# A change to a kernel

A Trainium2 kernel in raw Bass. Each change is traced through the code before it is run; then its result is given, and at the end why.

## The inputs

From the reference program:

~~~python
kernel_name = 'mk_perceiver_d2_seqx_r4_0e658d'
~~~

The reference program's inputs, by name, type and shape:

~~~text
x: float32 [16, 64, 256]
ctx_1024: float32 [16, 1024, 256]
mask_Bx1xSxS2_ik1: int32 [16, 1, 64, 1024]
L0_xattn_Wq: float32 [256, 256]
L0_xattn_bq: float32 [256]
L0_xattn_Wk: float32 [256, 256]
L0_xattn_bk: float32 [256]
L0_xattn_Wv: float32 [256, 256]
L0_xattn_bv: float32 [256]
L0_xattn_Wo: float32 [256, 256]
L0_xattn_bo: float32 [256]
L0_attn_w_qkv: float32 [768, 256]
L0_attn_wq_map: float32 [16, 16]
L0_attn_bq_map: float32 [16]
L0_attn_wk_map: float32 [16, 16]
L0_attn_bk_map: float32 [16]
L0_attn_w_out: float32 [256, 256]
L0_ffn_clip_x: float32 [1]
L0_ffn_clip_down: float32 [1]
L0_ffn_w_gate: float32 [704, 256]
L0_ffn_w_up: float32 [704, 256]
L0_ffn_w_down: float32 [256, 704]
L1_xattn_Wq: float32 [256, 256]
L1_xattn_bq: float32 [256]
L1_xattn_Wk: float32 [256, 256]
L1_xattn_bk: float32 [256]
L1_xattn_Wv: float32 [256, 256]
L1_xattn_bv: float32 [256]
L1_xattn_Wo: float32 [256, 256]
L1_xattn_bo: float32 [256]
L1_attn_Wq: float32 [16, 16, 16]
L1_attn_Wk: float32 [16, 16, 16]
L1_attn_Wv: float32 [16, 16, 16]
L1_attn_W_O: float32 [256, 256]
L1_ffn_w_gate: float32 [704, 256]
L1_ffn_w_up: float32 [704, 256]
L1_ffn_w_down: float32 [256, 704]
~~~

## The kernel

This version passes the check below. Parts that the changes do not touch are left out, as marked.

~~~python
from contextlib import ExitStack, contextmanager
import numpy as np
import concourse.bass as bass
from concourse import mybir
ALU = mybir.AluOpType
ACT = mybir.ActivationFunctionType
AX = mybir.AxisListType
F32 = mybir.dt.float32
F32R = mybir.dt.float32r
BF16 = mybir.dt.bfloat16
I32 = mybir.dt.int32
P = 128
B, S, D = 16, 64, 256
CTX = 1024
H, HD = 16, 16
FF = 704
FD = 2 * HD
TILES = B * S // P
KD = D // P
HPC = P // HD
IC = -(-FF // P)
I_LAST = FF - (IC - 1) * P
# ... lines 23 to 28 left out
ROUND = 1.5 * 2.0**23
PAIRS = H // 2
# ... lines 31 to 33 left out
    ident = np.eye(P, dtype=np.float32)
# ... lines 35 to 40 left out
    small = np.concatenate([head_scale, feat_mask, quad_scale, pair_ones], axis=1)
# ... lines 42 to 54 left out
def wait(eng, sem, count):
    if isinstance(count, int) and count <= 0:
        return
    eng.wait_ge(sem, count)
@contextmanager
def semaphores(nc, prefix):
    made = []
    def sem(name):
        made.append(nc.alloc_semaphore(f"{prefix}_{name}"))
        return made[-1]
    yield sem
    nc.clear_and_free_semaphores(made)
    nc.all_engine_barrier()
class Core:
    def __init__(self, nc, ctx, dram):
        self.nc, self.dram = nc, dram
        def sb(name, shape, dt=F32):
            return ctx.enter_context(nc.sbuf_tensor(name, shape, dt))
        self.lat = sb("lat", [P, TILES, D])
        self.xnT = sb("xnT", [P, KD, B * S])
        self.ident = sb("ident", [P, P])
        self.ident_bf = sb("ident_bf", [P, P], BF16)
        self.ones_row = sb("ones_row", [1, P])
        self.small = sb("small", [P, HPC + 4 + 4 + 2 * HD])
        self.causal_kq = sb("causal_kq", [P, P])
        self.causal_add = sb("causal_add", [P, P])
        self.head_scale = self.small[:, 0:HPC]
        self.feat_mask = self.small[:, HPC:HPC + 4]
        self.quad_scale = self.small[:, HPC + 4:HPC + 8]
# ... lines 84 to 92 stand in the diff
        self.stats_ready, self.mv_ready, self.var_ready = sem("stats_ready"), sem("mv_ready"), sem("var_ready")
        self.std_ready, self.rstd_step, self.xn_ready = sem("std_ready"), sem("rstd_step"), sem("xn_ready")
    def on_vector(self, dve):
# ... lines 96 to 109 left out
        for t in range(TILES):
            dve.tensor_scalar(self.xn[:, t, :], self.core.lat[:, t, :], self.mv[:, t, 0:1], self.rstd[:, t:t + 1],
                              ALU.subtract, ALU.mult).then_inc(self.xn_ready, 1)
# ... lines 113 to 203 stand in the diff
        v = sb("v", [P, 2, NCH, D])
        q_high = sb("q_high", [P, 2, KD, 2, 4, S], F32R)
        q_low = sb("q_low", [P, 2, KD, 2, 4, S], F32R)
# ... lines 207 to 212 stand in the diff
        spread = sb("spread", [P, PAIRS, 2 * HD])
        inv_rows = sb("inv_rows", [P, KD, P])
        scaled = sb("scaled", [P, KD, P])
        if masked:
            mask_i = sb("mask_i", [P, 2, CTX], I32)
            mask_add = sb("mask_add", [P, 2, CTX])
# ... lines 219 to 225 stand in the diff
        q_ready = sem("q_ready")
# ... lines 227 to 231 left out
        proj_taken = sem("proj_taken")
        k_high_ready = sem("k_high_ready")
# ... lines 234 to 242 left out
        out_taken = sem("out_taken")
        block = ctx.enter_context(nc.Block())
        def tiles(eng, body):
            body(0, False)
            with eng.Fori(1, TILES - 1) as t:
                body(t, False)
# ... lines 249 to 258 stand in the diff
                if masked:
                    wait(sp, mask_ready, b - 1)
                    for r in range(2):
                        sp.dma_start(mask_i[r * S:(r + 1) * S, c, :], d["mask"][bass.ds(b, 1), :, :].rearrange(
                            "a q s -> (a q) s")).then_inc(mask_loaded[c], 16)
# ... lines 264 to 270 left out
            def body(t, last):
                for c in range(2):
                    b = 2 * t + c
                    if not last:
                        sp.wait_ge(proj_taken, PAIRS * (b + 1))
# ... lines 276 to 285 stand in the diff
                m, half = u // 2, u % 2
                pool.wait_ge(k_high_ready, 8 * b + 2 * (u + 1))
                wait(pool, k_moved[u % 2], 64 * b + 32 * (u // 2))
                for r in range(2):
                    rows = slice(r * S, (r + 1) * S)
                    wait(pool, k_low_ready, 8 * b + 2 * u + r)
                    pool.tensor_tensor(k_low[rows, u % 2, :], k_full[rows, u % 2, :],
                                       k4[rows, c, m, r, half * 512:(half + 1) * 512].bitcast(F32),
                                       ALU.subtract).then_inc(k_low_ready, 1)
# ... lines 295 to 300 stand in the diff
                    shape = [P, KD * 2, 4, S]
                    q = q4[:, :, :, bass.ds(S * b, S)].rearrange("p m r q -> p (m r) q").unsqueeze(2)\
                        .broadcast_to(shape)
# ... lines 304 to 324 left out
            if masked:
# ... lines 326 to 348 stand in the diff
                pe.wait_ge(exp_done, g + 1)
                for x, (ready, taken) in enumerate(((trA_ready, trA_taken), (trB_ready, trB_taken))):
                    wait(pe, taken, g)
                    for n in range(4):
                        tr = pe.transpose(bank[:, TP + x, n * P:(n + 1) * P],
# ... lines 354 to 368 left out
            def inverse_sums(b):
                pe.wait_ge(spread_ready, b + 1)
                for m in range(KD):
                    for j in range(4):
                        mm = pe.matmul(bank[32 * j:32 * j + 32, OB, (2 + m) * P:(3 + m) * P],
# ... lines 374 to 379 stand in the diff
                    transposes(g - 1, (i + 1) % 2)
                if i % 4 == 1 and not (isinstance(g, int) and g == 1):
# ... lines 382 to 386 left out
            def body(t, last):
                for i in range(2 * PAIRS):
# ... lines 389 to 396 left out
                    for half in range(2):
                        for part in (q_high, q_low):
                            mm = pe.matmul(bank[:, SC + 2 * (i % 2) + half, :], part[:, c, m, r, 2 * j:2 * j + 2, :],
                                           k4[:, c, m, r, half * 512:(half + 1) * 512],
                                           start=(part is q_high), stop=(part is q_low))
# ... lines 402 to 420 stand in the diff
                if i % 4 == 0:
                    wait(act, pv_done, 4 * t + i // 4 - 1)
                nc.scalar.activation(probT[:, (i // 4) % 2, 0:4, i % 4, :],
                                     bank[:, TP, :].rearrange("p (n q) -> p n q", q=P), ACT.Copy).then_inc(trA_taken, 1)
# ... lines 425 to 434 left out
            def body(t, last):
                for i in range(2 * PAIRS):
# ... lines 437 to 444 left out
                    source = neg_logit[:, i % 2, :] if masked else \
                        bank[:, SC + 2 * (i % 2):SC + 2 * (i % 2) + 2, :].rearrange("p a n -> p (a n)")
                    nc.scalar.activation(prob[:, i % 2, :], source, ACT.Exp, bias=neg_max[:, i % 2:i % 2 + 1],
# ... lines 448 to 456 stand in the diff
        @block.vector
        def _(dve):
            def take_k(b, u, c):
                m, half = u // 2, u % 2
                dve.wait_ge(proj_taken, PAIRS * b + u + 1)
                if u == 0:
                    wait(dve, scores_ready, PAIRS * (b - 1))
                for r in range(2):
# ... lines 465 to 476 stand in the diff
                if i % 4 == 0:
                    wait(dve, pv_done, 4 * t + i // 4 - 1)
# ... lines 479 to 503 left out
            def body(t, last):
                for i in range(2 * PAIRS):
# ... lines 506 to 512 left out
                    if masked:
                        dve.memset(gate[:, i % 2:i % 2 + 1], 0.0)
                        dve.tensor_tensor_reduce(neg_logit[:, i % 2, :], scores, mask_add[:, c, :], -1.0, BIG,
                                                 ALU.add, ALU.min, neg_max[:, i % 2:i % 2 + 1]).then_inc(max_ready, 1)
                    else:
                        dve.tensor_reduce(neg_max[:, i % 2:i % 2 + 1], scores, AX.X, ALU.max,
# ... lines 519 to 564 stand in the diff
        self.oT = sb("oT", [P, 2, 4, P])
        self.den, self.inv = sb("den", [P, 2, H]), sb("inv", [P, 2, H])
        self.cat = sb("cat", [P, 2, D])
        self.o_ready, self.o_taken = sem("o_ready"), sem("o_taken")
        self.back_ready, self.den_step, self.cat_ready = sem("back_ready"), sem("den_step"), sem("cat_ready")
# ... lines 570 to 601 left out
        for rows, cat in parts:
# ... lines 603 to 605 left out
def linear_attention(core):
    nc, d, bank = core.nc, core.dram, core.bank
    G = 2 * H
    with ExitStack() as ctx:
        def sb(name, shape, dt=F32):
            return ctx.enter_context(nc.sbuf_tensor(f"la_{name}", shape, dt))
        sem = ctx.enter_context(semaphores(nc, "la"))
        ln = LayerNorm(core, sb, sem)
        ho = HeadOutput(core, sb, sem)
        w_qkv, w_out = sb("w_qkv", [P, KD, 3 * D]), sb("w_out", [P, KD, D])
        w_map, b_map = sb("w_map", [P, 2, P]), sb("b_map", [P, G * HD])
        zT = sb("zT", [P, 4, B * S])
        value = sb("value", [P, TILES, H, 2 * HD])
# ... lines 619 to 628 left out
        w_loaded, tr_ready, xnT_ready = sem("w_loaded"), sem("tr_ready"), sem("xnT_ready")
        ones_set, z_ready, z_taken = sem("ones_set"), sem("z_ready"), sem("z_taken")
        v_ready, v_taken = sem("v_ready"), sem("v_taken")
# ... lines 632 to 638 left out
        catt_ready, catT_ready, y_ready, y_taken = (sem("catt_ready"), sem("catT_ready"), sem("y_ready"),
                                                    sem("y_taken"))
        block = ctx.enter_context(nc.Block())
        BP, BFQ, BFK, BO = 4, 5, 6, 7
        @block.sync
        def _(sp):
            sp.dma_start(w_qkv[:, :, :], d["L0_attn_w_qkv"]).then_inc(w_loaded, 16)
            sp.dma_start(w_map[:, 0, :], d["L0_attn_wq_map"]).then_inc(w_loaded, 16)
            sp.dma_start(w_map[:, 1, :], d["L0_attn_wk_map"]).then_inc(w_loaded, 16)
            sp.dma_start(b_map[:, 0:D], d["L0_attn_bq_map"].partition_broadcast(P)).then_inc(w_loaded, 16)
            sp.dma_start(b_map[:, D:2 * D], d["L0_attn_bk_map"].partition_broadcast(P)).then_inc(w_loaded, 16)
            sp.dma_start(w_out[:, :, :], d["L0_attn_w_out"]).then_inc(w_loaded, 16)
# ... lines 651 to 670 left out
        def _(pe):
            for t in range(TILES):
                pe.wait_ge(ln.xn_ready, t + 1)
                for k in range(KD):
                    tr = pe.transpose(bank[:, 2 * (t // 4) + k, (t % 4) * P:(t % 4 + 1) * P],
# ... lines 676 to 698 stand in the diff
                for mc in range(4):
# ... lines 700 to 705 stand in the diff
                    tr = pe.transpose(bank[:, BO, k * P:(k + 1) * P], ho.cat[:, t % 2, k * P:(k + 1) * P],
                                      core.ident[:, :])
                tr.then_inc(catt_ready, 1)
            def output(t):
                pe.wait_ge(catT_ready, t + 1)
                for k in range(KD):
# ... lines 712 to 719 stand in the diff
                if t >= 2:
                    output_transposes(t - 2)
                if t < TILES:
# ... lines 723 to 725 left out
                    for n in range(4):
                        tr = pe.transpose(bank[:, BFK, n * P:(n + 1) * P],
# ... lines 728 to 751 left out
        def _(act):
            ln.on_scalar(act)
            for half in range(2):
                act.wait_ge(tr_ready, 4 * (half + 1))
                for k in range(KD):
                    act.activation(core.xnT[:, k, half * 512:(half + 1) * 512],
                                   bank[:, 2 * half + k, :], ACT.Copy).then_inc(xnT_ready, 1)
# ... lines 759 to 779 stand in the diff
                    act.wait_ge(catt_ready, t - 1)
                    act.activation(catT[:, c, :, :], bank[:, BO, 0:D].rearrange("p (k q) -> p k q", q=P),
                                   ACT.Copy).then_inc(catT_ready, 1)
# ... lines 783 to 852 left out
    nc, d, bank = core.nc, core.dram, core.bank
    HALF = B * S // 2
    with ExitStack() as ctx:
        def sb(name, shape, dt=F32):
            return ctx.enter_context(nc.sbuf_tensor(f"qf_{name}", shape, dt))
        sem = ctx.enter_context(semaphores(nc, "qf"))
        ln = LayerNorm(core, sb, sem)
# ... lines 860 to 882 left out
        w_loaded, clip_loaded = sem("w_loaded"), sem("clip_loaded")
# ... lines 884 to 890 left out
        hr_ready, hi_ready, y_ready, prod_ready, y_taken = (sem("hr_ready"), sem("hi_ready"), sem("y_ready"),
                                                            sem("prod_ready"), sem("y_taken"))
        block = ctx.enter_context(nc.Block())
        rows = [P] * (IC - 1) + [I_LAST]
        @block.sync
        def _(sp):
            for w, name in zip(w_raw[:2], ("gate", "up")):
                src = d[f"L0_ffn_w_{name}"]
                sp.dma_start(w[:, 0:IC - 1, :], src[0:(IC - 1) * P, :].rearrange("(c p) n -> p c n", p=P))\
                    .then_inc(w_loaded, 16)
                sp.dma_start(w[0:I_LAST, IC - 1, :], src[(IC - 1) * P:FF, :]).then_inc(w_loaded, 16)
            sp.dma_start(w_raw[2][:, :, :], d["L0_ffn_w_down"].rearrange("(c p) n -> p c n", p=P))\
                .then_inc(w_loaded, 16)
            sp.dma_start(clip[:, 0:1], d["L0_ffn_clip_x"].partition_broadcast(P)).then_inc(clip_loaded, 16)
            sp.dma_start(clip[:, 1:2], d["L0_ffn_clip_down"].partition_broadcast(P)).then_inc(clip_loaded, 16)
# ... lines 906 to 1101 left out
def causal_attention(core):
    nc, d, bank = core.nc, core.dram, core.bank
    with ExitStack() as ctx:
        def sb(name, shape, dt=F32):
            return ctx.enter_context(nc.sbuf_tensor(f"sa_{name}", shape, dt))
        sem = ctx.enter_context(semaphores(nc, "sa"))
        ln = LayerNorm(core, sb, sem)
# ... lines 1109 to 1114 left out
        value = sb("value", [P, TILES, H, 2 * HD])
# ... lines 1116 to 1118 left out
        probT = sb("probT", [P, 2, 4, 4, P])
# ... lines 1120 to 1122 left out
        w_loaded, ones_set, tr_ready, xnT_ready = sem("w_loaded"), sem("ones_set"), sem("tr_ready"), sem("xnT_ready")
        qk_ready, q_taken, k_taken = sem("qk_ready"), sem("q_taken"), sem("k_taken")
        v_ready, v_taken = sem("v_ready"), sem("v_taken")
# ... lines 1126 to 1128 left out
        pt_ready, pt_taken, y_ready, y_taken = sem("pt_ready"), sem("pt_taken"), sem("y_ready"), sem("y_taken")
        block = ctx.enter_context(nc.Block())
        BO, BB = 6, 7
        @block.sync
        def _(sp):
            for w, name in ((w_q, "Wq"), (w_k, "Wk"), (w_v, "Wv")):
                sp.dma_start(w[:, :, :], d[f"L1_attn_{name}"]).then_inc(w_loaded, 16)
            for c in range(2):
                sp.dma_start(w_o[c * S:(c + 1) * S, :, :], d["L1_attn_W_O"].rearrange("(u s) n -> s u n", s=S))\
                    .then_inc(w_loaded, 16)
# ... lines 1139 to 1187 left out
            def output(t):
                pe.wait_ge(ho.cat_ready, 2 * (t + 1))
                scrambled = cat_pad[:, t % 2, :, :].rearrange("p c (r u) -> p u c r", u=4)
                for u in range(4):
                    mm = pe.matmul(bank[:, BB, 0:D], scrambled[:, u, :, :], w_o[:, u, :],
                                   start=(u == 0), stop=(u == 3))
                mm.then_inc(y_ready, 1)
# ... lines 1195 to 1236 left out
            def exponentials(t):
                act.wait_ge(dist_ready, t + 1)
                if t >= 2:
                    act.wait_ge(pt_ready, 4 * (t - 1))
                act.activation(prob[:, t % 2, :, :], logit[:, t % 2, :, :], ACT.Exp).then_inc(exp_ready, 1)
# ... lines 1242 to 1298 left out
    nc, d, bank = core.nc, core.dram, core.bank
    HF = FF // 2
    with ExitStack() as ctx:
        def sb(name, shape, dt=F32):
            return ctx.enter_context(nc.sbuf_tensor(f"ff_{name}", shape, dt))
        sem = ctx.enter_context(semaphores(nc, "ff"))
        ln = LayerNorm(core, sb, sem)
        w_raw = [sb("w_gate", [P, IC, D]), sb("w_up", [P, IC, D]), sb("w_down", [P, KD, FF])]
        wq = [sb("wq_gate", [P, IC, D]), sb("wq_up", [P, IC, D]), sb("wq_down", [P, KD, FF])]
# ... lines 1308 to 1318 left out
        w_loaded, pad_set, q_step = sem("w_loaded"), sem("pad_set"), sem("q_step")
        xq_ready, wq_ready, tr_ready, xnT_ready = sem("xq_ready"), sem("wq_ready"), sem("tr_ready"), sem("xnT_ready")
        wt_ready, wt_taken = sem("wt_ready"), sem("wt_taken")
        g_ready, u_ready, silu_ready, hid_ready = sem("g_ready"), sem("u_ready"), sem("silu_ready"), sem("hid_ready")
        hq_ready, ht_ready, ht_taken, y_ready, y_taken = (sem("hq_ready"), sem("ht_ready"), sem("ht_taken"),
                                                          sem("y_ready"), sem("y_taken"))
        stored = sem("stored")
        block = ctx.enter_context(nc.Block())
        rows = [P] * (IC - 1) + [I_LAST]
        @block.sync
        def _(sp):
            for w, name in zip(w_raw[:2], ("gate", "up")):
                src = d[f"L1_ffn_w_{name}"]
                sp.dma_start(w[:, 0:IC - 1, :], src[0:(IC - 1) * P, :].rearrange("(c p) n -> p c n", p=P))\
                    .then_inc(w_loaded, 16)
                sp.dma_start(w[0:I_LAST, IC - 1, :], src[(IC - 1) * P:FF, :]).then_inc(w_loaded, 16)
            sp.dma_start(w_raw[2][:, :, :], d["L1_ffn_w_down"].rearrange("(c p) n -> p c n", p=P))\
                .then_inc(w_loaded, 16)
            for t in range(TILES):
                sp.wait_ge(y_taken, t + 1)
                sp.dma_start(out[:, t, :], core.lat[:, t, :]).then_inc(stored, 16)
            sp.wait_ge(stored, 16 * TILES)
        @block.gpsimd
        def _(pool):
            for w in w_raw[:2]:
                pool.memset(w[I_LAST:P, IC - 1, :], 0.0).then_inc(pad_set, 1)
# ... lines 1345 to 1364 left out
            def output(t):
                dve.wait_ge(y_ready, t + 1)
                dve.tensor_tensor(core.lat[:, t, :], bank[:, 7, 0:D], core.lat[:, t, :], ALU.add)\
                    .then_inc(y_taken, 1)
# ... lines 1369 to 1478 left out
def store(core, out):
    nc = core.nc
    with ExitStack() as ctx:
        stored = ctx.enter_context(semaphores(nc, "st"))("stored")
        block = ctx.enter_context(nc.Block())
        @block.sync
        def _(sp):
            sp.dma_start(out, core.lat[:, :, :]).then_inc(stored, 16)
            sp.wait_ge(stored, 16)
STAGES = 6
def cross(core, layer):
# ... lines 1490 to 1498 stand in the diff
        stages = [lambda: cross(core, 0), lambda: linear_attention(core), lambda: int8_ffn(core),
# ... lines 1500 to 1530 left out
    for layer in range(2):
# ... lines 1532 to 1543 left out
    feed, dram = {}, {}
    for name, a in arrays.items():
        feed[f"in_{name}"] = a
        dram[name] = nc.dram_tensor(f"in_{name}", a.shape, mybir.dt.from_np(a.dtype), kind="ExternalInput").ap()
# ... lines 1548 to 1552 left out
~~~

## The check

Each version is built for the chip and then run in the instruction-level simulator with its race detector on. The run must end, and the outputs must be finite and agree with the reference within bounds. A version can fail by a data race, a semaphore race, a deadlock, NaN or inf, wrong values, a read of memory that it has not written, or a refusal by the build. The simulator fills memory that was never written with NaN and refuses most reads of bytes that still belong to an earlier tile.

## Change 1, to the kernel above

~~~diff
--- before.py
+++ after.py
@@ -84,9 +84,9 @@
         self.pair_ones = self.small[:, HPC + 8:HPC + 8 + 2 * HD]
         self.bank = ctx.enter_context(nc.psum_tensor("bank", [P, 8, 512], F32))
 class LayerNorm:
-    def __init__(self, core, sb, sem):
+    def __init__(self, core, sb, sem, xn=None):
         self.core = core
-        self.xn = sb("xn", [P, TILES, D])
+        self.xn = sb("xn", [P, TILES, D]) if xn is None else xn
         self.stats, self.mv = sb("stats", [P, TILES, 6]), sb("mv", [P, TILES, 2])
         self.var, self.std = sb("var", [P, TILES]), sb("std", [P, TILES])
         self.rstd, self.fix = sb("rstd", [P, TILES]), sb("fix", [P, TILES])
@@ -113,91 +113,19 @@
     def on_scalar(self, act):
         act.wait_ge(self.var_ready, 1)
         act.activation(self.std[:, :], self.var[:, :], ACT.Sqrt).then_inc(self.std_ready, 1)
-def cross_queries(core, layer, first):
-    nc, d = core.nc, core.dram
-    q4 = core.q4
-    with ExitStack() as ctx:
-        def sb(name, shape, dt=F32):
-            return ctx.enter_context(nc.sbuf_tensor(f"cq{layer}_{name}", shape, dt))
-        sem = ctx.enter_context(semaphores(nc, f"cq{layer}"))
-        ln = LayerNorm(core, sb, sem)
-        xn, xn_ready = ln.xn, ln.xn_ready
-        wq, bq = sb("wq", [P, KD, D]), sb("bq", [P, KD])
-        x_loaded, const_loaded, w_loaded = sem("x_loaded"), sem("const_loaded"), sem("w_loaded")
-        tr_ready, xnT_ready = sem("tr_ready"), sem("xnT_ready")
-        q_ready, q_taken, q_doubled, identb = sem("q_ready"), sem("q_taken"), sem("q_doubled"), sem("identb")
-        block = ctx.enter_context(nc.Block())
-        @block.sync
-        def _(sp):
-            if first:
-                sp.dma_start(core.lat[:, :, :], d["x"]).then_inc(x_loaded, 16)
-                sp.dma_start(core.ident[:, :], d["c_ident"]).then_inc(const_loaded, 16)
-                sp.dma_start(core.small[:, :], d["c_small"]).then_inc(const_loaded, 16)
-                sp.dma_start(core.causal_kq[:, :], d["c_causal_kq"]).then_inc(const_loaded, 16)
-                sp.dma_start(core.causal_add[:, :], d["c_causal_add_qk"]).then_inc(const_loaded, 16)
-            sp.dma_start(wq[:, :, :], d[f"L{layer}_xattn_Wq"]).then_inc(w_loaded, 16)
-            sp.dma_start(bq[:, :], d[f"L{layer}_xattn_bq"]).then_inc(w_loaded, 16)
-            sp.wait_ge(q_taken, 8)
-            for r in range(2):
-                sp.dma_start(q4[(1 - r) * S:(2 - r) * S, :, r, :], q4[r * S:(r + 1) * S, :, r, :])\
-                    .then_inc(q_doubled, 16)
-            sp.wait_ge(q_doubled, 32)
-        @block.vector
-        def _(dve):
-            if first:
-                dve.wait_ge(x_loaded, 16)
-            ln.on_vector(dve)
-            if first:
-                dve.wait_ge(const_loaded, 64)
-                dve.tensor_copy(core.ident_bf[:, :], core.ident[:, :]).then_inc(identb, 1)
-                dve.memset(core.ones_row[:, :], 1.0).then_inc(identb, 1)
-        @block.tensor
-        def _(pe):
-            if first:
-                pe.wait_ge(const_loaded, 64)
-            for t in range(TILES):
-                pe.wait_ge(xn_ready, t + 1)
-                for k in range(KD):
-                    tr = pe.transpose(core.bank[:, 2 * (t // 4) + k, (t % 4) * P:(t % 4 + 1) * P],
-                                      xn[:, t, k * P:(k + 1) * P], core.ident[:, :])
-                tr.then_inc(tr_ready, 1)
-            pe.wait_ge(w_loaded, 32)
-            for half in range(2):
-                pe.wait_ge(xnT_ready, 2 * (half + 1))
-                for m in range(KD):
-                    for k in range(KD):
-                        mm = pe.matmul(core.bank[:, 4 + 2 * half + m, :], wq[:, k, m * P:(m + 1) * P],
-                                       core.xnT[:, k, half * 512:(half + 1) * 512],
-                                       start=(k == 0), stop=(k == KD - 1))
-                    mm.then_inc(q_ready, 1)
-        @block.scalar
-        def _(act):
-            ln.on_scalar(act)
-            for half in range(2):
-                act.wait_ge(tr_ready, 4 * (half + 1))
-                for k in range(KD):
-                    nc.scalar.activation(core.xnT[:, k, half * 512:(half + 1) * 512],
-                                         core.bank[:, 2 * half + k, :], ACT.Copy).then_inc(xnT_ready, 1)
-            act.wait_ge(w_loaded, 32)
-            for half in range(2):
-                for m in range(KD):
-                    act.wait_ge(q_ready, 2 * half + m + 1)
-                    for r in range(2):
-                        rows = slice(r * S, (r + 1) * S)
-                        act.activation(q4[rows, m, r, half * 512:(half + 1) * 512],
-                                       core.bank[rows, 4 + 2 * half + m, :],
-                                       ACT.Identity, bias=bq[rows, m:m + 1]).then_inc(q_taken, 1)
-def cross_attention(core, layer, masked):
+def cross_attention(core, layer, masked, first):
     nc, d = core.nc, core.dram
     q4, attnT = core.q4, core.attnT
     bank = core.bank
     SC, TP, PJ, OB = 0, 4, 6, 7
+    FIRST_BANKS = (0, 1, 2, 3, 4, 5, 7, 6)
     with ExitStack() as ctx:
         def sb(name, shape, dt=F32):
             return ctx.enter_context(nc.sbuf_tensor(f"ca{layer}_{name}", shape, dt))
         sem = ctx.enter_context(semaphores(nc, f"ca{layer}"))
         wk, wv = sb("wk", [P, KD, D]), sb("wv", [P, KD, D])
         bk, bv = sb("bk", [P, KD]), sb("bv", [P, D])
+        wo, bo = wk, bv
         ctxT = sb("ctxT", [P, 2, KD, CTX])
         k4 = sb("k4", [P, 2, KD, 2, CTX], F32R)
         k_full, k_low = sb("k_full", [P, 2, 512]), sb("k_low", [P, 2, 512], F32R)
@@ -207,6 +135,10 @@
         q_full = sb("q_full", [P, KD, 2, 4, S])
         prob = sb("prob", [P, 2, CTX])
         probT = sb("probT", [P, 2, NCH, 4, P])
+        ln = LayerNorm(core, sb, sem, probT[:, 0, :, :, :].rearrange("p n j q -> p (n j q)")[:, 0:TILES * D].rearrange(
+            "p (t d) -> p t d", d=D))
+        wq = probT[:, 1, :, :, :].rearrange("p n j q -> p (n j q)")[:, 0:KD * D].rearrange("p (k d) -> p k d", d=D)
+        bq = sb("bq", [P, KD])
         neg_max = sb("neg_max", [P, 2])
         row_sum = sb("row_sum", [P, 2, PAIRS])
         inv_sum = sb("inv_sum", [P, PAIRS])
@@ -219,7 +151,15 @@
             neg_logit = sb("neg_logit", [P, 2, CTX])
             zero, gate, pool_gate = sb("zero", [P, 1]), sb("gate", [P, 2]), sb("pool_gate", [P, 2])
             zero_set = sem("zero_set")
-        w_loaded = sem("w_loaded")
+        x_loaded, const_loaded = sem("x_loaded"), sem("const_loaded")
+        kv_loaded, wq_loaded = sem("kv_loaded"), sem("wq_loaded")
+        tr_ready, xnT_ready = sem("tr_ready"), sem("xnT_ready")
+        qT_ready = sem("qT_ready")
+        q_taken = [sem("q_taken0"), sem("q_taken1")]
+        q_doubled = [sem("q_doubled0"), sem("q_doubled1")]
+        identb = sem("identb")
+        wo_loaded, bias_added = sem("wo_loaded"), sem("bias_added")
+        y_ready, y_taken = sem("y_ready"), sem("y_taken")
         ctx_loaded = [sem("ctx_loaded0"), sem("ctx_loaded1")]
         mask_loaded = [sem("mask_loaded0"), sem("mask_loaded1")]
         q_parts = sem("q_parts")
@@ -249,10 +189,6 @@
             body(TILES - 1, True)
         @block.sync
         def _(sp):
-            sp.dma_start(wk[:, :, :], d[f"L{layer}_xattn_Wk"]).then_inc(w_loaded, 16)
-            sp.dma_start(wv[:, :, :], d[f"L{layer}_xattn_Wv"]).then_inc(w_loaded, 16)
-            sp.dma_start(bk[:, :], d[f"L{layer}_xattn_bk"]).then_inc(w_loaded, 16)
-            sp.dma_start(bv[:, :], d[f"L{layer}_xattn_bv"].partition_broadcast(P)).then_inc(w_loaded, 16)
             def load(b, t, c):
                 sp.dma_start(ctxT[:, c, :, :], d["ctxT"][bass.ds(b, 1), :, :, :].rearrange(
                     "a p k s -> p (a k) s")).then_inc(ctx_loaded[c], 16)
@@ -276,10 +212,31 @@
                         load(b + 2, t + 1, c)
                     if not (last and c == 1):
                         move_low(b + 1, 1 - c)
-            for c in range(2):
-                load(c, 0, c)
+            if first:
+                sp.dma_start(core.lat[:, :, :], d["x"]).then_inc(x_loaded, 16)
+            sp.dma_start(wk[:, :, :], d[f"L{layer}_xattn_Wk"]).then_inc(kv_loaded, 16)
+            load(0, 0, 0)
+            sp.dma_start(bk[:, :], d[f"L{layer}_xattn_bk"]).then_inc(kv_loaded, 16)
+            sp.dma_start(wv[:, :, :], d[f"L{layer}_xattn_Wv"]).then_inc(kv_loaded, 16)
+            sp.dma_start(bv[:, :], d[f"L{layer}_xattn_bv"].partition_broadcast(P)).then_inc(kv_loaded, 16)
+            if first:
+                for memory, name in ((core.ident, "c_ident"), (core.small, "c_small"),
+                                     (core.causal_kq, "c_causal_kq"), (core.causal_add, "c_causal_add_qk")):
+                    sp.dma_start(memory[:, :], d[name]).then_inc(const_loaded, 16)
+            sp.dma_start(wq, d[f"L{layer}_xattn_Wq"]).then_inc(wq_loaded, 16)
+            sp.dma_start(bq[:, :], d[f"L{layer}_xattn_bq"]).then_inc(wq_loaded, 16)
+            load(1, 0, 1)
             move_low(0, 0)
+            for half in range(2):
+                sp.wait_ge(q_taken[half], 4)
+                tokens = slice(half * 512, (half + 1) * 512)
+                for r in range(2):
+                    sp.dma_start(q4[(1 - r) * S:(2 - r) * S, :, r, tokens], q4[r * S:(r + 1) * S, :, r, tokens])\
+                        .then_inc(q_doubled[half], 16)
             tiles(sp, body)
+            sp.wait_ge(proj_taken, PAIRS * B)
+            sp.dma_start(wo[:, :, :], d[f"L{layer}_xattn_Wo"]).then_inc(wo_loaded, 16)
+            sp.dma_start(bo[:, :], d[f"L{layer}_xattn_bo"].partition_broadcast(P)).then_inc(wo_loaded, 16)
         @block.gpsimd
         def _(pool):
             def split_k(b, u, c):
@@ -295,6 +252,8 @@
             def body(t, last):
                 for c in range(2):
                     b = 2 * t + c
+                    if isinstance(b, int) and b == 1:
+                        pool.wait_ge(q_doubled[1], 32)
                     wait(pool, scores_ready, PAIRS * (b - 1))
                     wait(pool, q_ready, b)
                     pool.wait_ge(k_low_ready, 8 * (b + 1))
@@ -326,23 +285,30 @@
                 pool.wait_ge(k_low_ready, 8)
                 pool.memset(zero[:, :], 0.0).then_inc(zero_set, 1)
                 pool.wait_ge(zero_set, 1)
+            if first:
+                pool.wait_ge(const_loaded, 64)
+            pool.wait_ge(q_doubled[0], 32)
             tiles(pool, body)
+            pool.wait_ge(wo_loaded, 32)
+            pool.tensor_tensor(core.lat[:, :, :], core.lat[:, :, :],
+                               bo[:, :].unsqueeze(1).broadcast_to([P, TILES, D]), ALU.add).then_inc(bias_added, 1)
         @block.tensor
         def _(pe):
-            def project(b, u, c, tt):
+            def project(b, u, c, tt, unit_bank=PJ):
                 if u == 0:
                     pe.wait_ge(ctx_loaded[c], 16 * (tt + 1))
-                wait(pe, proj_taken, PAIRS * b + u)
+                if not (isinstance(b, int) and b == 0):
+                    wait(pe, proj_taken, PAIRS * b + u)
                 if u < 4:
                     m, half = u // 2, u % 2
                     for k in range(KD):
-                        mm = pe.matmul(bank[:, PJ, :], wk[:, k, m * P:(m + 1) * P],
+                        mm = pe.matmul(bank[:, unit_bank, :], wk[:, k, m * P:(m + 1) * P],
                                        ctxT[:, c, k, half * 512:(half + 1) * 512], start=(k == 0), stop=(k == KD - 1))
                 else:
                     for r in range(2):
                         ch = 2 * (u - 4) + r
                         for k in range(KD):
-                            mm = pe.matmul(bank[:, PJ, r * D:(r + 1) * D], ctxT[:, c, k, ch * P:(ch + 1) * P],
+                            mm = pe.matmul(bank[:, unit_bank, r * D:(r + 1) * D], ctxT[:, c, k, ch * P:(ch + 1) * P],
                                            wv[:, k, :], start=(k == 0), stop=(k == KD - 1))
                 mm.then_inc(proj_ready, 1)
             def transposes(g, par):
@@ -374,6 +340,13 @@
                                        spread[:, 4 * m + j, :], core.ident[:, :],
                                        start=True, stop=True, tile_position=(0, 32 * j))
                 mm.then_inc(inv_ready, 1)
+            def output(tile):
+                pe.wait_ge(out_taken, 2 * (tile + 1))
+                wait(pe, y_taken, tile)
+                for k in range(KD):
+                    mm = pe.matmul(bank[:, PJ, 0:D], attnT[:, k, tile * P:(tile + 1) * P], wo[:, k, :],
+                                   start=(k == 0), stop=(k == KD - 1))
+                mm.then_inc(y_ready, 1)
             def lagging(t, i):
                 g = 2 * PAIRS * t + i
                 if not (isinstance(g, int) and g == 0) and i <= 2 * PAIRS:
@@ -402,19 +375,46 @@
                     mm.then_inc(scores_ready, 1)
                     if not (last and c == 1):
                         project(b + 1, p, 1 - c, t + c)
+                    elif p == 0:
+                        pe.wait_ge(wo_loaded, 32)
+                    else:
+                        output(p - 1)
                     lagging(t, i)
-            pe.wait_ge(w_loaded, 64)
-            for u in range(PAIRS):
-                project(0, u, 0, 0)
+            pe.wait_ge(kv_loaded, 64)
+            for u in range(4):
+                project(0, u, 0, 0, FIRST_BANKS[u])
+            if first:
+                pe.wait_ge(const_loaded, 64)
+            for t in range(TILES):
+                pe.wait_ge(ln.xn_ready, t + 1)
+                for k in range(KD):
+                    tr = pe.transpose(bank[:, FIRST_BANKS[4 + 2 * (t // 4) + k], (t % 4) * P:(t % 4 + 1) * P],
+                                      ln.xn[:, t, k * P:(k + 1) * P], core.ident[:, :])
+                tr.then_inc(tr_ready, 1)
+            pe.wait_ge(wq_loaded, 32)
+            pe.wait_ge(k_high_ready, 8)
+            for half in range(2):
+                pe.wait_ge(xnT_ready, 2 * (half + 1))
+                for m in range(KD):
+                    for k in range(KD):
+                        mm = pe.matmul(bank[:, FIRST_BANKS[2 * half + m], :], wq[:, k, m * P:(m + 1) * P],
+                                       core.xnT[:, k, half * 512:(half + 1) * 512],
+                                       start=(k == 0), stop=(k == KD - 1))
+                    mm.then_inc(qT_ready, 1)
+            for u in range(4, PAIRS):
+                project(0, u, 0, 0, FIRST_BANKS[u])
+            for taken in q_taken:
+                pe.wait_ge(taken, 4)
             tiles(pe, body)
             for i in range(2 * PAIRS, 2 * PAIRS + 4):
                 lagging(TILES - 1, i)
+            output(TILES - 1)
         @block.scalar
         def _(act):
-            def take_k(b, u):
+            def take_k(b, u, unit_bank=PJ):
                 act.wait_ge(proj_ready, PAIRS * b + u + 1)
                 wait(act, k_low_ready, 8 * b + 2 * (u - 1))
-                act.activation(k_full[:, u % 2, :], bank[:, PJ, :], ACT.Identity,
+                act.activation(k_full[:, u % 2, :], bank[:, unit_bank, :], ACT.Identity,
                                bias=bk[:, u // 2:u // 2 + 1]).then_inc(proj_taken, 1)
             def take_transposes(t, i):
                 act.wait_ge(trA_ready, 2 * PAIRS * t + i + 1)
@@ -448,9 +448,21 @@
                                          scale=-1.0 if masked else 1.0,
                                          accum_out=row_sum[:, c, p:p + 1]).then_inc(exp_done, 1)
                     lagging(t, i)
-            act.wait_ge(w_loaded, 64)
+            ln.on_scalar(act)
+            act.wait_ge(kv_loaded, 64)
             for u in range(4):
-                take_k(0, u)
+                take_k(0, u, FIRST_BANKS[u])
+            for half in range(2):
+                act.wait_ge(tr_ready, 4 * (half + 1))
+                for k in range(KD):
+                    act.activation(core.xnT[:, k, half * 512:(half + 1) * 512],
+                                   bank[:, FIRST_BANKS[4 + 2 * half + k], :], ACT.Copy).then_inc(xnT_ready, 1)
+            act.wait_ge(wq_loaded, 32)
+            for n in range(4):
+                half, m = n // 2, n % 2
+                act.wait_ge(qT_ready, n + 1)
+                act.activation(q4[0:S, m, 0, half * 512:(half + 1) * 512], bank[0:S, FIRST_BANKS[n], :],
+                               ACT.Identity, bias=bq[0:S, m:m + 1]).then_inc(q_taken[half], 1)
             tiles(act, body)
             for i in range(2 * PAIRS, 2 * PAIRS + 4):
                 lagging(TILES - 1, i)
@@ -465,12 +477,17 @@
                     rows = slice(r * S, (r + 1) * S)
                     dve.tensor_copy(k4[rows, c, m, r, half * 512:(half + 1) * 512],
                                     k_full[rows, u % 2, :]).then_inc(k_high_ready, 1)
-            def take_v(b, u, c):
+            def take_output(tile):
+                dve.wait_ge(bias_added, 1)
+                dve.wait_ge(y_ready, tile + 1)
+                dve.tensor_tensor(core.lat[:, tile, :], bank[:, PJ, 0:D], core.lat[:, tile, :],
+                                  ALU.add).then_inc(y_taken, 1)
+            def take_v(b, u, c, unit_bank=PJ):
                 n = u - 4
                 dve.wait_ge(proj_ready, PAIRS * b + u + 1)
                 if n == 0:
                     wait(dve, pv_done, 2 * (b - 1))
-                dve.tensor_tensor(v[:, c, 2 * n:2 * n + 2, :], bank[:, PJ, :].rearrange("p (r d) -> p r d", r=2),
+                dve.tensor_tensor(v[:, c, 2 * n:2 * n + 2, :], bank[:, unit_bank, :].rearrange("p (r d) -> p r d", r=2),
                                   bv[:, :].unsqueeze(1).broadcast_to([P, 2, D]), ALU.add).then_inc(proj_taken, 1)
             def take_transposes(t, i):
                 dve.wait_ge(trB_ready, 2 * PAIRS * t + i + 1)
@@ -519,46 +536,31 @@
                                           negate=True).then_inc(max_ready, 1)
                     if not (last and c == 1):
                         (take_k if p < 4 else take_v)(b + 1, p, 1 - c)
+                    elif p > 0:
+                        take_output(p - 1)
                     lagging(t, i)
-            dve.wait_ge(w_loaded, 64)
-            for u in range(PAIRS):
-                (take_k if u < 4 else take_v)(0, u, 0)
+            if first:
+                dve.wait_ge(x_loaded, 16)
+            ln.on_vector(dve)
+            dve.wait_ge(kv_loaded, 64)
+            for u in range(4):
+                take_k(0, u, 0)
+            dve.wait_ge(wq_loaded, 32)
+            for n in range(4):
+                half, m = n // 2, n % 2
+                dve.wait_ge(qT_ready, n + 1)
+                dve.tensor_scalar(q4[S:P, m, 1, half * 512:(half + 1) * 512], bank[S:P, FIRST_BANKS[n], :],
+                                  bq[S:P, m:m + 1], None, ALU.add).then_inc(q_taken[half], 1)
+            for u in range(4, PAIRS):
+                take_v(0, u, 0, FIRST_BANKS[u])
+            if first:
+                dve.wait_ge(const_loaded, 64)
+                dve.tensor_copy(core.ident_bf[:, :], core.ident[:, :]).then_inc(identb, 1)
+                dve.memset(core.ones_row[:, :], 1.0).then_inc(identb, 1)
             tiles(dve, body)
             for i in range(2 * PAIRS, 2 * PAIRS + 4):
                 lagging(TILES - 1, i)
-def cross_output(core, layer):
-    nc, d = core.nc, core.dram
-    with ExitStack() as ctx:
-        def sb(name, shape, dt=F32):
-            return ctx.enter_context(nc.sbuf_tensor(f"co{layer}_{name}", shape, dt))
-        sem = ctx.enter_context(semaphores(nc, f"co{layer}"))
-        wo, bo = sb("wo", [P, KD, D]), sb("bo", [P, D])
-        w_loaded, bias_added, y_ready, y_taken = sem("w_loaded"), sem("bias_added"), sem("y_ready"), sem("y_taken")
-        block = ctx.enter_context(nc.Block())
-        @block.sync
-        def _(sp):
-            sp.dma_start(wo[:, :, :], d[f"L{layer}_xattn_Wo"]).then_inc(w_loaded, 16)
-            sp.dma_start(bo[:, :], d[f"L{layer}_xattn_bo"].partition_broadcast(P)).then_inc(w_loaded, 16)
-        @block.tensor
-        def _(pe):
-            pe.wait_ge(w_loaded, 32)
-            for t in range(TILES):
-                for k in range(KD):
-                    mm = pe.matmul(core.bank[:, t, 0:D], core.attnT[:, k, t * P:(t + 1) * P], wo[:, k, :],
-                                   start=(k == 0), stop=(k == KD - 1))
-                mm.then_inc(y_ready, 1)
-        @block.gpsimd
-        def _(pool):
-            pool.wait_ge(w_loaded, 32)
-            nc.gpsimd.tensor_tensor(core.lat[:, :, :], core.lat[:, :, :],
-                                    bo[:, :].unsqueeze(1).broadcast_to([P, TILES, D]), ALU.add).then_inc(bias_added, 1)
-        @block.vector
-        def _(dve):
-            dve.wait_ge(bias_added, 1)
-            for t in range(TILES):
-                dve.wait_ge(y_ready, t + 1)
-                dve.tensor_tensor(core.lat[:, t, :], core.bank[:, t, 0:D], core.lat[:, t, :],
-                                  ALU.add).then_inc(y_taken, 1)
+            take_output(TILES - 1)
 class HeadOutput:
     def __init__(self, core, sb, sem):
         self.core = core
@@ -676,23 +678,6 @@
                                       ln.xn[:, t, k * P:(k + 1) * P], core.ident[:, :])
                 tr.then_inc(tr_ready, 1)
             pe.wait_ge(w_loaded, 96)
-            for n in range(8):
-                half, mc = n // 4, n % 4
-                pe.wait_ge(xnT_ready, 2 * (half + 1))
-                if n >= 2:
-                    pe.wait_ge(z_taken, n - 1)
-                for k in range(KD):
-                    mm = pe.matmul(bank[:, 4 + n % 2, :], w_qkv[:, k, mc * P:(mc + 1) * P],
-                                   core.xnT[:, k, half * 512:(half + 1) * 512], start=(k == 0), stop=(k == KD - 1))
-                mm.then_inc(z_ready, 1)
-            for t in range(TILES):
-                if t >= 2:
-                    pe.wait_ge(v_taken, t - 1)
-                for k in range(KD):
-                    mm = pe.matmul(bank[:, 6 + t % 2, 0:D], core.xnT[:, k, t * P:(t + 1) * P],
-                                   w_qkv[:, k, 2 * D:3 * D], start=(k == 0), stop=(k == KD - 1))
-                mm.then_inc(v_ready, 1)
-            pe.wait_ge(z_taken, 8)
             def feature_map(t):
                 if t >= 1:
                     pe.wait_ge(pre_ready, t)
@@ -700,6 +685,28 @@
                     mm = pe.matmul(bank[:, BP, mc * P:(mc + 1) * P], zT[:, mc, t * P:(t + 1) * P],
                                    w_map[:, mc // 2, :], start=True, stop=True)
                 mm.then_inc(p_ready, 1)
+            for n in range(8):
+                half, mc = n // 4, n % 4
+                pe.wait_ge(xnT_ready, 2 * (half + 1))
+                if n >= 2:
+                    pe.wait_ge(z_taken, n - 1)
+                for k in range(KD):
+                    mm = pe.matmul(bank[:, 5 + n % 2, :], w_qkv[:, k, mc * P:(mc + 1) * P],
+                                   core.xnT[:, k, half * 512:(half + 1) * 512], start=(k == 0), stop=(k == KD - 1))
+                mm.then_inc(z_ready, 1)
+                if n == 4:
+                    pe.wait_ge(z_taken, 4)
+                    feature_map(0)
+                if n == 6:
+                    feature_map(1)
+            pe.wait_ge(z_taken, 8)
+            for t in range(TILES):
+                if t >= 2:
+                    pe.wait_ge(v_taken, t - 1)
+                for k in range(KD):
+                    mm = pe.matmul(bank[:, 6 + t % 2, 0:D], core.xnT[:, k, t * P:(t + 1) * P],
+                                   w_qkv[:, k, 2 * D:3 * D], start=(k == 0), stop=(k == KD - 1))
+                mm.then_inc(v_ready, 1)
             def output_transposes(t):
                 pe.wait_ge(ho.cat_ready, t + 1)
                 for k in range(KD):
@@ -712,8 +719,6 @@
                     mm = pe.matmul(bank[:, BO, D:2 * D], catT[:, t % 2, k, :], w_out[:, k, :],
                                    start=(k == 0), stop=(k == KD - 1))
                 mm.then_inc(y_ready, 1)
-            feature_map(0)
-            feature_map(1)
             pe.wait_ge(v_taken, TILES)
             for t in range(TILES + 2):
                 c = t % 2
@@ -759,21 +764,21 @@
             for n in range(8):
                 half, mc = n // 4, n % 4
                 act.wait_ge(z_ready, n + 1)
-                act.activation(zT[:, mc, half * 512:(half + 1) * 512], bank[:, 4 + n % 2, :],
+                act.activation(zT[:, mc, half * 512:(half + 1) * 512], bank[:, 5 + n % 2, :],
                                ACT.Copy).then_inc(z_taken, 1)
-            act.wait_ge(ones_set, 2)
-            for t in range(TILES):
-                act.wait_ge(v_ready, t + 1)
-                act.activation(value[:, t, :, 0:HD], bank[:, 6 + t % 2, 0:D].rearrange("p (h f) -> p h f", f=HD),
-                               ACT.Copy).then_inc(v_taken, 1)
             def exponentials(t):
                 act.wait_ge(dist_hi, t + 1)
                 act.wait_ge(dist_lo, t + 1)
                 if t >= 2:
                     act.wait_ge(feat_ready, t - 1)
                 act.activation(expd[:, t % 2, :, :, :], dist[:, t % 2, :, :, :], ACT.Exp).then_inc(exp_ready, 1)
-            exponentials(0)
-            exponentials(1)
+            act.wait_ge(ones_set, 2)
+            for t in range(TILES):
+                act.wait_ge(v_ready, t + 1)
+                act.activation(value[:, t, :, 0:HD], bank[:, 6 + t % 2, 0:D].rearrange("p (h f) -> p h f", f=HD),
+                               ACT.Copy).then_inc(v_taken, 1)
+                if t in (0, 3):
+                    exponentials(t // 3)
             for t in range(TILES + 2):
                 c = t % 2
                 if t >= 2:
@@ -1490,9 +1495,7 @@
     with ExitStack() as ctx:
         core.q4 = ctx.enter_context(core.nc.sbuf_tensor(f"q4_{layer}", [P, KD, 2, B * S], F32))
         core.attnT = ctx.enter_context(core.nc.sbuf_tensor(f"attnT{layer}", [P, KD, B * S], F32))
-        cross_queries(core, layer, layer == 0)
-        cross_attention(core, layer, layer == 0)
-        cross_output(core, layer)
+        cross_attention(core, layer, layer == 0, layer == 0)
 def perceiver(nc, dram, out):
     with ExitStack() as ctx:
         core = Core(nc, ctx, dram)
~~~

### Trace

1. The diff, in order.
 - `LayerNorm` takes an optional `xn`.
 - `cross_queries` goes; `cross_attention` gains `first`, `FIRST_BANKS = (0,1,2,3,4,5,7,6)` and `wo, bo = wk, bv`.
 - `ln.xn` and `wq` become views of `probT[:, 0]` and `probT[:, 1]`; `bq` is new.
 - New semaphores: `kv_loaded`, `wq_loaded`, `q_taken[2]`, `q_doubled[2]`, `wo_loaded`, `bias_added`, `y_ready`, `y_taken` and others.
 - SP: new load order, `q4` doubling, late `wo`/`bo` loads.
 - Pool: waits on `q_doubled` and `const_loaded`, and the bias add on `lat`.
 - PE: prologue over all eight banks; `output(tile)` in bank `PJ` = 6 during the last half trip.
 - ACT and DVE: matching prologues; `take_output`.
 - `cross_output` goes.
 - `linear_attention`: z in banks 5/6, earlier `feature_map`, exponentials among the value copies.

2. Space, in bytes per partition. Core: 8192+8192+512+256+512+192+512+512 = 18880. `q4` and `attnT`: 24576. The masked stage before the change:
 - `wk`/`wv` 4096, `bk` 8, `bv` 1024, `ctxT` 16384, `k4` 32768, `k_full`/`k_low` 8192, `v` 16384
 - `q_high`/`q_low` 16384, `q_full` 4096, `prob` 8192, `probT` 32768
 - `spread`, `inv_rows`, `scaled` 3072; masks and `neg_logit` 24576; small tensors 124

 That gives 168068, and 211524 in all. Added: stats 192, mv 64, four of 32, `bq` 8, so 392, giving 211916. The Trainium skill puts usable space at about 208 KiB, 212992. About 1 KiB is left, and rounding the few small tensors up to 32 bytes costs about 150. It fits.

3. Aliased views. One half of `probT` is 8·4·128 = 4096 elements; `xn` needs 2048 and `wq` 512. Can a probability copy overwrite `xn` or `wq` while PE still reads? The first copy follows `trA_ready`/`trB_ready`, which PE raises in `tiles`, after its `xnT_ready` waits and the q matmuls. ACT and DVE have also waited `qT_ready` up to 4. Closed.

4. PSUM prologue. K units 0–3 go to banks 0–3. Transposes go to 4,5 for tokens 0–511 and 7,6 for the rest. ACT reads 4,5 at `tr_ready` 4, while PE writes 7,6. The q matmuls return to banks 0–3 after `pe.wait_ge(k_high_ready, 8)`; DVE raises that by 2 per unit, each after `proj_taken` u+1, so ACT has read all four. V units 4–7 write 4,5,7,6 after `xnT_ready` 4. Scores in banks 0–3 follow `q_taken` 4 on both halves. `project(1,0)` waits `proj_taken` 8, so banks 4–7 are drained before probability transposes and PV, which come at i = 1 or later.

5. Bank n is read by ACT on rows 0–63 and by DVE on rows 64–127, perhaps at once. Is that a collision? The Trainium skill's PSUM page says different quadrants of one bank run clean. PE is by then in another bank. Closed. DVE's operands are one PSUM tensor and a pointer scalar in SBUF, both from partition 64, legal.

6. `proj_taken` has two incrementers. In the prologue ACT makes 1–4; DVE's `take_v` starts only after its own `take_k` for u = 3 waited for 4. `q_taken[half]` gets two from ACT and two from DVE and is waited only at the full 4. `kv_loaded` 64, `wq_loaded` 32, `const_loaded` 64 and `q_doubled` 32 are also full totals.

7. q data. ACT writes `q4[0:S, m, 0]`, DVE `q4[S:P, m, 1]`; the DMAs fill the other halves. Pool waits `q_doubled[0]` before its tiles and `q_doubled[1]` at b = 1. Half 1 is needed from b = 8. Fine.

8. Prologue cycle? DVE starts with the layer norm, paired with `ln.on_scalar`, ACT's first work. PE's K units need only loads. ACT's unit 2 needs `k_low_ready` 2, from Pool after `k_high_ready`, from DVE. Pool's units 2 and 3 need `k_moved`; SP reaches `move_low(0, 0)` before it waits for `q_taken`. PE's q matmuls need `k_high_ready` and `xnT_ready`, neither dependent on later PE work. No cycle.

9. Constants. PE waits 64 before its transposes, Pool and DVE before their tiles. `identb` has no waiter, but the printed uses of this stage take `core.ident`; later stages follow a barrier.

10. `wo` over `wk`. `proj_taken` ends at 8 + 15·8 = 128 = `PAIRS * B`. SP waits for exactly that, so every read of `wk` by PE and of `bv` by DVE is over. Pool and PE wait `wo_loaded` 32. Pool's bias add also follows DVE's early reads of `lat` through that chain.

11. Last half trip, t = 7, c = 1. At i = 8 PE issues scores, then waits `wo_loaded`; that needs `take_v(15, 7)`, done by DVE at i = 7 before its own `lagging`. No circle. At i = 9 PE runs `output(0)` and DVE waits `bias_added`, from Pool after its body. Pool's printed waits there, `scores_ready` 112, `q_ready` 15 and `k_low_ready` 128, are met earlier. `output(1)` waits `y_taken` 1, given at i = 9. `output(6)` at i = 15 waits `out_taken` 14, batches 0–13, finished about i = 3. `output(7)` follows the tail with 16, and `y_taken` 7 has come.

12. Does `out_taken` cover the write of `attnT`? The incrementing lines are left out. The threshold 2·(tile+1) fits one increment per batch with two batches per tile; 16 at the end fits B. Nothing printed contradicts it, though this cannot be closed fully. Pool had no tail after its tiles, so it does not do the final batch.

13. `linear_attention`. z alternates banks 5,6; `n - 1` counts guard reuse. `feature_map(0)` after `z_taken` 4 reads columns 0–127, all four mc written, into free bank 4. `feature_map(1)` waits `pre_ready` 1. V in banks 6,7 follows `z_taken` 8. ACT calls `exponentials(0)` at t = 0 and `(1)` at t = 3; PE has issued both feature maps before V. The DVE order is left out, but those inputs come from p, not from values. PE's main loop still waits `v_taken` 8, so bank 5 and 6 reuse is safe.

14. The riskiest new access is PE reading `attnT` within the stage, held by `pe.wait_ge(out_taken, 2 * (tile + 1))`; next comes the `wo` load over `wk`, held by `sp.wait_ge(proj_taken, PAIRS * B)`. No printed line leads to a failure, so the forecast is a pass, with doubt over the unseen `out_taken` increment and the unseen DVE order.

Verdict before the run: it passes the check (chance of passing: 78 in 100).

### Result

The version passed the check.

## Why change 1 passed

A near version failed with a semaphore race:

~~~text
SemaphoreRace: DVE (I-2631) increments semaphore 114:ca0_q_taken from 4 to 5 and is not ordered after SP (I-82)'s wait for it >= 4, which can be met by Activation (I-2145) (incremented it to 2), Activation (I-2147) (incremented it to 4) and also by Activation (I-2145) (incremented it to 2) and this update: on hardware the wait may pass after either.
~~~

From that version to this one (the hunks that bear on the fault; 16 others are left out):

~~~diff
--- before.py
+++ after.py
@@ -155,7 +156,9 @@
         tr_ready, xnT_ready = sem("tr_ready"), sem("xnT_ready")
         qT_ready = sem("qT_ready")
-        q_taken = sem("q_taken")
+        q_taken = [sem("q_taken0"), sem("q_taken1")]
         q_doubled = [sem("q_doubled0"), sem("q_doubled1")]
         identb = sem("identb")
+        wo_loaded, bias_added = sem("wo_loaded"), sem("bias_added")
+        y_ready, y_taken = sem("y_ready"), sem("y_taken")
         ctx_loaded = [sem("ctx_loaded0"), sem("ctx_loaded1")]
         mask_loaded = [sem("mask_loaded0"), sem("mask_loaded1")]
@@ -226,5 +229,5 @@
             move_low(0, 0)
             for half in range(2):
-                sp.wait_ge(q_taken, 4 * (half + 1))
+                sp.wait_ge(q_taken[half], 4)
                 tokens = slice(half * 512, (half + 1) * 512)
                 for r in range(2):
@@ -440,5 +463,5 @@
                 act.wait_ge(qT_ready, n + 1)
                 act.activation(q4[0:S, m, 0, half * 512:(half + 1) * 512], bank[0:S, FIRST_BANKS[n], :],
-                               ACT.Identity, bias=bq[0:S, m:m + 1]).then_inc(q_taken, 1)
+                               ACT.Identity, bias=bq[0:S, m:m + 1]).then_inc(q_taken[half], 1)
             tiles(act, body)
             for i in range(2 * PAIRS, 2 * PAIRS + 4):
@@ -521,5 +551,5 @@
                 dve.wait_ge(qT_ready, n + 1)
                 dve.tensor_scalar(q4[S:P, m, 1, half * 512:(half + 1) * 512], bank[S:P, FIRST_BANKS[n], :],
-                                  bq[S:P, m:m + 1], None, ALU.add).then_inc(q_taken, 1)
+                                  bq[S:P, m:m + 1], None, ALU.add).then_inc(q_taken[half], 1)
             for u in range(4, PAIRS):
                 take_v(0, u, 0, FIRST_BANKS[u])
~~~

The easiest place to break is the doubling of `q4` by SP. Two engines fill each half: ACT writes `q4[0:S, m, 0, ...]`, DVE writes `q4[S:P, m, 1, ...]`, two updates apiece. SP must start its copies of a half only after all four.

This version gives each half its own counter, `q_taken = [sem("q_taken0"), sem("q_taken1")]`. Both writers use `.then_inc(q_taken[half], 1)`, and SP uses `sp.wait_ge(q_taken[half], 4)`. Four is the total of that counter, so only the full set can meet the wait.

The near version had one `q_taken`, with waits of `4 * (half + 1)`. ACT and DVE both wait only on `qT_ready`, so either may run ahead into the second half. The message says DVE's increment from 4 to 5 is not ordered after SP's wait for 4, and that this update could help meet it. That update is likely DVE's first for half 1, and the wait SP's first. A count of 4 could then be one ACT update and three DVE updates, with an ACT write of half 0 still missing. SP copying unwritten rows in that case is not run.

The rule is the message's: a wait must not be satisfiable by different sets of increments in which one engine's increment can replace another's missing one. The code's per-half totals satisfy it.

On a chip. No chip run of this version is shown, and a pass in the simulator leaves that open.

The trace in hindsight. The forecast was right. Step 6 decided it: "`q_taken[half]` gets two from ACT and two from DVE and is waited only at the full 4". It did not spell out that a shared counter would let one engine's half 1 stand in for the other's half 0.

The byte total of step 2 recounts to 211916.

Step 12 rested on the left-out `out_taken` increment, and step 13 on the left-out DVE order of `linear_attention`. The pass settles both doubts for the simulator only.

To carry over. When two engines increment one semaphore over successive halves and a third waits for an intermediate count, check whether one engine's next-half increment can replace the other's missing one. A counter per half, waited at its full total, removes that choice.
